# A change to a kernel

A Trainium2 kernel in raw Bass. Each change is traced through the code before it is run; then its result is given, and at the end why.

## The inputs

The reference program's inputs, by name, type and shape:

~~~text
L0_attn_x: float32 [4, 512, 128]
L0_attn_Wq: float32 [128, 128]
L0_attn_bq: float32 [128]
L0_attn_Wk: float32 [128, 128]
L0_attn_bk: float32 [128]
L0_attn_Wv: float32 [128, 128]
L0_attn_bv: float32 [128]
L0_ffn_W_enc: float32 [128, 256]
L0_ffn_b_enc: float32 [256]
L0_ffn_W_s2c: float32 [256, 64]
L0_ffn_b_s2c: float32 [64]
L0_ffn_Wr: float32 [64, 8]
L0_ffn_br: float32 [8]
L0_ffn_W1: float32 [8, 64, 128]
L0_ffn_b1: float32 [8, 128]
L0_ffn_W2: float32 [8, 128, 64]
L0_ffn_b2: float32 [8, 64]
L0_ffn_W_c2s: float32 [64, 256]
L0_ffn_b_c2s: float32 [256]
L0_ffn_W_dec: float32 [256, 128]
L0_ffn_b_dec: float32 [128]
L0_ffn_ln_g: float32 [128]
L0_ffn_ln_b: float32 [128]
~~~

## The kernel

This version passes the check below. Parts that the changes do not touch are left out, as marked.

~~~python
from contextlib import ExitStack
import concourse.bass as bass
from concourse import mybir
ALU = mybir.AluOpType
ACT = mybir.ActivationFunctionType
AX_X = mybir.AxisListType.X
F32 = mybir.dt.float32
BF16 = mybir.dt.bfloat16
# ... lines 9 to 15 stand in the diff
    W_enc, b_enc, W_s2c, b_s2c, Wr, br, W1, b1, W2, b2,
    W_c2s, b_c2s, W_dec, b_dec, ln_g, ln_b,
    out,
):
    B, S, D = x.shape
    H = W_enc.shape[1]
    M = W_s2c.shape[1]
    E = Wr.shape[1]
    EH = W1.shape[2]
    T = S // P
    TH = T // 2
    SH = S // 2
    HC = H // P
# ... lines 29 to 33 left out
    x_dram = x.rearrange("b (p t) d -> b p t d", t=T)
    out_dram = out.rearrange("b (p t) d -> b p t d", t=T)
    gates_dram = [nc.dram_tensor(f"gates{b}", [E, S], F32) for b in range(B)]
    with ExitStack() as ctx:
# ... lines 38 to 41 left out
        def sem(name):
            return ctx.enter_context(nc.semaphore(name))
        ident = sb("ident", [P, P])
        ones = sb("ones", [P, P])
        ones_bf = sb("ones_bf", [P, P], BF16)
# ... lines 47 to 50 left out
        w_qkv = sb("w_qkv", [P, 3, D])
        b_qk = sb("b_qk", [P, 2])
        bv_row = sb("bv_row", [1, D])
# ... lines 54 to 84 left out
        b_dec_stack = sb("b_dec_stack", [P, D], BF16)
        g_all = sb("g_all", [P, D])
        b_all = sb("b_all", [P, D])
        x_in = sb("x_in", [P, B, T, D])
        x_mid = sb("x_mid", [P, B, T, D])
        x_out = sb("x_out", [P, B, T, D])
# ... lines 91 to 122 left out
        z1 = sb("z1", [P, 2, T, D])
        z = sb("z", [P, 2, T, D])
        zn = sb("zn", [P, 2, T, D])
        LN_X, LN_ATT, LN_MID, LN_DEC, LN_Z = range(5)
        HALVES = [(0, TH), (TH, T)]
        def parts(n, b):
            if n in (LN_ATT, LN_MID):
# ... lines 130 to 135 stand in the diff
        stats = sb("stats", [P, 5, 2, T, 6])
        mean_var = sb("mean_var", [P, 5, 2, T, 2])
        eps_term = sb("eps_term", [P, 2, T])
        var_eps = sb("var_eps", [P, 5, 2, T])
        rstd = sb("rstd", [P, 5, 2, T])
# ... lines 141 to 145 left out
        ps_t = psum("ps_t", [P, S])
        ps_a = psum("ps_a", [P, S])
        ps_o = psum("ps_o", [P, 2, S])
        ps_c = psum("ps_c", [P, 2, S])
        def xnT_halves(b):
            return [(ps_a, 0, S)] if b else [(ps_a, 0, SH), (ps_t, SH, S)]
# ... lines 152 to 159 left out
        def logit_banks(b):
            return ps_c if b == 0 else ps_o
        HIDDEN_BANKS = [(ps_s, ps_c, ps_s, ps_c), (ps_s, ps_c, ps_o, ps_s), (ps_o, ps_s, ps_o, ps_s)]
# ... lines 163 to 165 left out
        def spikes2_bank(b, h, c):
            return (ps_s if b == B - 1 and c else ps_c)[:, h, c * SH:(c + 1) * SH]
        def gates_bank(b):
# ... lines 169 to 180 stand in the diff
        d_s2c = sem("d_s2c")
        d_router = sem("d_router")
# ... lines 183 to 197 left out
        g_rstd = [sem(f"g_rstd{n}") for n in range(5)]
        g_mean = sem("g_mean")
        g_out = sem("g_out")
# ... lines 201 to 218 left out
        pe_h = sem("pe_h")
# ... lines 220 to 237 left out
        a_c2s = sem("a_c2s")
        a_dec_square = sem("a_dec_square")
        a_zn = sem("a_zn")
# ... lines 241 to 261 left out
        v_gate = sem("v_gate")
        v_gated = sem("v_gated")
# ... lines 264 to 277 stand in the diff
            for half in range(2):
                sp.dma_start(bias_rows[R_S2C:R_S2C + 1, half * M:(half + 1) * M], row(b_s2c)).then_inc(d_rows, 16)
            sp.dma_start(x_in[:, 1], x_dram[1]).then_inc(d_x[1][0], 16)
            sp.dma_start(w_s2c_raw[:, :, :], W_s2c.rearrange("(c p) m -> p c m", p=P)).then_inc(d_s2c, 16)
            sp.dma_start(w_enc[:, :], W_enc).then_inc(d_enc, 16)
            for half in range(2):
                sp.dma_start(w_r[half * M:(half + 1) * M], Wr).then_inc(d_router, 16)
            sp.dma_start(br_all[:, :], br.partition_broadcast(P)).then_inc(d_router, 16)
            sp.dma_start(w2[:, :, :], W2.rearrange("e h m -> h e m")).then_inc(d_w2, 16)
            sp.dma_start(b2_rows[:, :], b2).then_inc(d_w2, 16)
            sp.dma_start(w_dec_raw[:, :, :], W_dec.rearrange("(c p) d -> p c d", p=P)).then_inc(d_dec, 16)
            sp.dma_start(b_dec_row[:, :], row(b_dec)).then_inc(d_dec, 16)
            for half in range(2):
                sp.dma_start(w1[half * M:(half + 1) * M], W1.rearrange("e m h -> m e h")).then_inc(d_w1, 16)
            sp.dma_start(x_in[:, 2], x_dram[2]).then_inc(d_x[2][0], 16)
            for half in range(2):
                sp.dma_start(w_c2s[half * M:(half + 1) * M], W_c2s).then_inc(d_c2s, 16)
            sp.dma_start(g_all[:, :], ln_g.partition_broadcast(P)).then_inc(d_ln, 16)
            sp.dma_start(b_all[:, :], ln_b.partition_broadcast(P)).then_inc(d_ln, 16)
# ... lines 297 to 306 stand in the diff
                sp.dma_start(gates_dram[b].ap(), gateT[0:E, b % 2]).then_inc(d_gate_out, 16)
                sp.wait_ge(d_gate_out, 16 * (b + 1))
                if b >= 2:
                    sp.wait_ge(v_gated, E * (b - 1))
                for e in range(E):
                    sp.dma_start(gate_all[:, b % 2, e:e + 1],
# ... lines 313 to 319 left out
            sp.wait_ge(d_out, 16 * parts_done(LN_Z, B - 1, 1))
        @block.gpsimd
        def _(pool):
# ... lines 323 to 333 left out
            def inverse_std(n, b, i):
                t0, t1 = parts(n, b)[i]
                part = (slice(None), n, b % 2, slice(t0, t1))
                pool.wait_ge(v_veps[n], parts_done(n, b, i))
# ... lines 338 to 348 stand in the diff
                inverse_std(LN_X, 0, h)
            nc.gpsimd.memset(ones_bf[:, :], 1.0).then_inc(g_ones, 1)
            for h in range(2):
                inverse_std(LN_X, 1, h)
            pool.wait_ge(d_s2c, 16)
            nc.gpsimd.tensor_scalar(w_s2c[:, :, :], w_s2c_raw[:, :, :], 0.5, None, ALU.mult).then_inc(g_s2c, 1)
            nc.gpsimd.memset(b1_diag[:, :, :], 0.0).then_inc(g_zero_rows, 1)
            nc.gpsimd.memset(b_dec_stack[:, :], 0.0).then_inc(g_zero_rows, 1)
# ... lines 357 to 364 left out
            for h in range(2):
                inverse_std(LN_ATT, 1, h)
                inverse_std(LN_MID, 1, h)
            inverse_std(LN_X, 3, 0)
            for b in range(2):
                m = b + 2
                inverse_std(LN_ATT, m, 0)
                inverse_std(LN_MID, m, 0)
                if b >= 1:
# ... lines 374 to 396 stand in the diff
                act.wait_ge(pe_wa, 1)
                nc.scalar.activation(w_a[:, :], ps_c[:, 1, 0:D], ACT.Identity, scale=SCALE / P ** 2).then_inc(a_wa, 1)
            def xnT_out(b):
                for i, (bank, s0, s1) in enumerate(xnT_halves(b)):
# ... lines 401 to 403 left out
                    nc.scalar.activation(xnT[:, b % 2, s0:s1], bank[:, s0:s1], ACT.Identity,
                                         bias=ones[:, 0:1]).then_inc(a_xnT, 1)
            def y_out(b):
                for i, (bank, s0, s1) in enumerate(y_halves(b)):
                    act.wait_ge(pe_y, b + i + (b > 0) + 1)
                    nc.scalar.activation(yT[:, b % 2, s0:s1], bank[:, s0:s1], ACT.Identity).then_inc(a_y, 1)
# ... lines 410 to 413 left out
            def exps(b, t):
                act.wait_ge(v_max, T * b + t + 1)
                nc.scalar.activation(probs[:, b % 2, t], ps_s[:, t % 2], ACT.Exp, bias=neg_max[:, b % 2, t:t + 1],
                                     accum_out=prob_sum[:, b % 2, t:t + 1]).then_inc(a_exp, 1)
# ... lines 418 to 429 left out
            def spike(b, c):
                act.wait_ge(pe_enc, HC * b + c + 1)
                nc.scalar.activation(spikes[:, b % 2, c], enc_bank(b, c), ACT.Tanh,
                                     bias=bias_half[:, c:c + 1], scale=0.5).then_inc(a_enc, 1)
            def cont_out(b):
# ... lines 435 to 437 left out
                nc.scalar.activation(cont[:, b % 2], cont_bank(b)[:, 0:SH], ACT.Identity, bias=b_cont[:, :]).then_inc(a_cont, 1)
# ... lines 439 to 448 left out
            def moe_out(b):
                act.wait_ge(pe_moe, b + 1)
                nc.scalar.activation(moeT[:, b % 2], ps_t[:, 0:SH], ACT.Identity).then_inc(a_moe, 1)
            def spike2(b, c):
                act.wait_ge(pe_c2s, b + 1)
                nc.scalar.activation(spikes2[:, b % 2, c].rearrange("p (h s) -> p h s", h=2),
                                     ps_c[:, :, c * SH:(c + 1) * SH], ACT.Tanh,
                                     bias=bias_half[:, HC + c:HC + c + 1], scale=0.5).then_inc(a_c2s, 1)
            def spike2_last(h, c):
                b = B - 1
                act.wait_ge(pe_c2s, b + c + 1)
                nc.scalar.activation(spikes2[:, b % 2, c, h * SH:(h + 1) * SH], spikes2_bank(b, h, c),
                                     ACT.Tanh, bias=bias_half[:, HC + c:HC + c + 1], scale=0.5).then_inc(a_c2s, 1)
            def dec_square(b, i):
                if b == B - 1:
                    act.wait_ge(pe_dec, parts_done(LN_DEC, b, i))
                else:
                    act.wait_ge(v_z1, parts_done(LN_DEC, b, i))
                for t in range(*parts(LN_DEC, b)[i]):
# ... lines 468 to 489 stand in the diff
            xnT_out(0)
            y_out(0)
            exps(0, 0)
            exps(0, 1)
# ... lines 494 to 516 left out
            spike(0, 0)
            spike(0, 1)
            attn_squares(1, 1)
            xnT_out(2)
# ... lines 521 to 532 stand in the diff
                pT_out(m, 0)
                if b >= 1:
                    second_exp(b)
                exps(m, 2)
                pT_out(m, 1)
                gate_out(b)
                exps(m, 3)
# ... lines 540 to 546 left out
                if b >= 1:
                    dec_square(b - 1, 0)
# ... lines 549 to 551 left out
                hT_out(n)
                spike(n, 0)
# ... lines 554 to 603 stand in the diff
                    pe.wait_ge(a_y, 2)
                elif b == 2:
# ... lines 606 to 612 stand in the diff
                    mm.then_inc(pe_xnT, 1)
            def project_y(b):
                if b == 0:
                    pe.wait_ge(a_wa, 1)
                for i, (bank, s0, s1) in enumerate(y_halves(b)):
                    pe.wait_ge(a_xnT, b + i + (b > 0) + 1)
                    nc.tensor.matmul(bank[:, s0:s1], w_a[:, :], xnT[:, b % 2, s0:s1],
# ... lines 620 to 630 left out
            def scores(b, t):
                if b == 0 and t == 0:
                    pe.wait_ge(a_xnT, 2)
                if b == 0:
                    pe.wait_ge(a_y, t // TH + 1)
# ... lines 636 to 657 left out
            def attend(b, t):
                pe.wait_ge(a_pT, T * b + t + 1)
                if t == 0:
                    pe.wait_ge(a_v, b + 1)
                if b >= 1 and t % TH == 0:
                    pe.wait_ge(v_mid, T * (b - 1) + t + TH)
                if b == B - 1 and t == 0:
                    pe.wait_ge(v_logit, B - 2)
                for k in range(T):
                    mm = nc.tensor.matmul(attn_out(t), probsT[:, b % 2, t, k], v[:, b % 2, k],
                                          start=(k == 0), stop=(k == T - 1))
                if t % TH == TH - 1:
                    mm.then_inc(pe_o, 1)
# ... lines 671 to 702 left out
            def route(b):
                pe.wait_ge(a_cont, b + 1)
                if b == 0:
                    pe.wait_ge(d_router, 48)
                for u in range(TH):
                    for h in range(2):
                        half = slice(h * M, (h + 1) * M)
                        mm = nc.tensor.matmul(logit_banks(b)[:, h, u * E:(u + 1) * E],
                                              cont[half, b % 2, u * P:(u + 1) * P], w_r[half, :], start=True, stop=True)
# ... lines 712 to 717 stand in the diff
            def hidden_pair(b, p):
                if b == 0 and p == 0:
                    pe.wait_ge(d_w1, 32)
                if b < 2:
                    if p == 1:
                        pe.wait_ge(a_gT, b + 1)
                        if b == 1:
                            pe.wait_ge(v_z1, b)
                            pe.wait_ge(a_dec_square, T * b)
                    if p >= 2:
                        pe.wait_ge(v_gated, E * b + 2 * (p - 1))
                elif b == 2:
                    if p == 0:
# ... lines 731 to 737 stand in the diff
                    else:
                        pe.wait_ge(v_gated, E * b + 2)
                else:
                    pe.wait_ge(v_gated, (E * 2 + 6, E * 3, E * 3 + 2, E * 3 + 4)[p])
                for e in range(2 * p, 2 * p + 2):
                    for h in range(2):
                        half = slice(h * M, (h + 1) * M)
                        mm = nc.tensor.matmul(hidden_banks(b, e)[:, h], w1[half, e], cont[half, b % 2],
                                              start=True, stop=True)
                mm.then_inc(pe_h, 1)
            def expert_biases(b):
                pe.wait_ge(a_gT, b + 1)
                if b == 0:
                    pe.wait_ge(v_b2, 1)
# ... lines 752 to 757 stand in the diff
                    nc.tensor.matmul(ps_t[h * M:(h + 1) * M, 0:SH], b2_plus[:, :], gateT[:, b % 2, h * SH:(h + 1) * SH],
                                     start=True, stop=False)
            def expert_out(b, e):
                pe.wait_ge(v_gated, E * b + e + 1)
                for h in range(2):
                    mm = nc.tensor.matmul(ps_t[h * M:(h + 1) * M, 0:SH], w2[:, e], gated[:, e, h * SH:(h + 1) * SH],
# ... lines 764 to 766 left out
            def to_spikes(b):
                pe.wait_ge(a_moe, b + 1)
# ... lines 769 to 775 stand in the diff
                        half = slice(h * M, (h + 1) * M)
# ... lines 777 to 780 left out
            def decode(b, t):
                if b == 0 and t == 0:
# ... lines 783 to 798 stand in the diff
            project_v(0)
# ... lines 800 to 808 stand in the diff
            turn_probs(0, 2)
            attend(0, 1)
            pe.wait_ge(g_s2c, 1)
            for h in range(2):
                for c in range(HC):
                    mm = nc.tensor.matmul(ps_c[h * M:(h + 1) * M, 1, 0:1], w_s2c[:, c], ones[:, 0:1],
# ... lines 815 to 830 left out
            nc.tensor.matmul(ps_c[:, 0, 0:D], ones[0:1, :], b_dec_mid0[:, :], start=False, stop=True).then_inc(pe_bdec, 1)
# ... lines 832 to 853 left out
            for b in range(2):
# ... lines 855 to 858 left out
                if b >= 1:
                    decode(b - 1, 0)
                    decode(b - 1, 1)
                attend(m, 0)
# ... lines 863 to 881 stand in the diff
                expert_biases(b)
                expert_out(b, 0)
                expert_out(b, 1)
                hidden_pair(b, 2)
                expert_out(b, 2)
                expert_out(b, 3)
                hidden_pair(b, 3)
# ... lines 889 to 899 left out
                to_spikes(b)
# ... lines 901 to 916 stand in the diff
            hidden_pair(2, 3)
# ... lines 918 to 921 left out
            hidden_pair(3, 0)
# ... lines 923 to 938 left out
            for h in range(2):
                pe.wait_ge(a_c2s, HC * (B - 1) + HC * (h + 1))
# ... lines 941 to 943 left out
        def _(dve):
            def statistics(n, b, i, source):
                t0, t1 = parts(n, b)[i]
                part = slice(t0, t1)
                for t in range(t0, t1):
                    nc.vector.bn_stats(stats[:, n, b % 2, t], source(t)).then_inc(v_stats[n], 1)
                for t in range(t0, t1):
                    dve.wait_ge(v_stats[n], T * b + t + 1)
                    nc.vector.bn_aggr(mean_var[:, n, b % 2, t], stats[:, n, b % 2, t]).then_inc(v_mv[n], 1)
                dve.wait_ge(v_mv[n], T * b + t1)
                nc.vector.tensor_scalar(var_eps[:, n, b % 2, part], mean_var[:, n, b % 2, part, 1], EPS, None,
                                        ALU.add).then_inc(v_veps[n], 1)
            def normed(n, b, i, source, result, done):
                t0, t1 = parts(n, b)[i]
                dve.wait_ge(g_rstd[n], parts_done(n, b, i))
                for t in range(t0, t1):
                    nc.vector.tensor_scalar(result(t), source(t), mean_var[:, n, b % 2, t, 0:1], inv(n, b, t),
# ... lines 961 to 970 stand in the diff
            def row_max(b, t):
# ... lines 972 to 974 left out
            def attn_var(b, h):
                dve.wait_ge(a_exp, T * b + TH * (h + 1))
                part = slice(TH * h, TH * (h + 1))
                nc.vector.scalar_tensor_tensor(eps_term[:, b % 2, part], prob_sum[:, b % 2, part], EPS,
                                               prob_sum[:, b % 2, part], ALU.mult, ALU.mult).then_inc(v_epst, 1)
                dve.wait_ge(v_epst, 2 * b + h + 1)
                dve.wait_ge(a_square, T * b + TH * (h + 1))
                nc.vector.scalar_tensor_tensor(var_eps[:, LN_ATT, b % 2, part], square_sum[:, b % 2, part], 1.0 / D,
                                               eps_term[:, b % 2, part], ALU.mult,
                                               ALU.add).then_inc(v_veps[LN_ATT], 1)
            def mid_stats(b, h):
                dve.wait_ge(g_rstd[LN_ATT], parts_done(LN_ATT, b, h))
                for t in range(TH * h, TH * (h + 1)):
                    nc.vector.scalar_tensor_tensor(x_mid[:, b, t], attn_out(t), inv(LN_ATT, b, t), x_in[:, b, t],
                                                   ALU.mult, ALU.add).then_inc(v_mid, 1)
                dve.wait_ge(v_mid, T * b + TH * (h + 1))
# ... lines 991 to 993 left out
            def router_top(b):
                i = b % 2
                dve.wait_ge(pe_logit, b + 1)
                if b == 0:
                    dve.wait_ge(d_router, 48)
                nc.vector.tensor_tensor(logits[:, i].rearrange("p (r u) e -> p r u e", r=2),
                                        logit_banks(b)[:, :, 0:2 * E].rearrange("p r (u e) -> p r u e", u=2),
                                        br_all[:, :].unsqueeze(1).unsqueeze(1).to_broadcast([P, 2, 2, E]),
                                        ALU.add).then_inc(v_logit, 1)
                dve.wait_ge(v_logit, b + 1)
                for t in range(T):
                    nc.vector.max(top[:, i, t], logits[:, i, t]).then_inc(v_top, 1)
# ... lines 1006 to 1011 stand in the diff
                i = b % 2
                def wide(w):
                    return w[:, i].unsqueeze(2).to_broadcast([P, T, E])
                count = 9 * b
                if b == 0:
                    dve.wait_ge(g_const, 10)
                dve.wait_ge(v_topno, T * (b + 1))
                for pick, j in ((pick1, 0), (pick2, 1)):
                    nc.vector.tensor_tensor(pick[:, i], expert_no[:, :].unsqueeze(1).to_broadcast([P, T, E]),
                                            top_no[:, i, :, j:j + 1].to_broadcast([P, T, E]),
                                            ALU.is_equal).then_inc(v_gate, 1)
                dve.wait_ge(a_e2, b + 1)
                nc.vector.tensor_scalar(e_sum[:, i], e2[:, i], 1.0, None, ALU.add).then_inc(v_gate, 1)
                dve.wait_ge(v_gate, count + 3)
                nc.vector.reciprocal(w_first[:, i], e_sum[:, i]).then_inc(v_gate, 1)
                dve.wait_ge(v_gate, count + 4)
                nc.vector.tensor_tensor(w_second[:, i], e2[:, i], w_first[:, i], ALU.mult).then_inc(v_gate, 1)
                nc.vector.tensor_tensor(pick1[:, i], pick1[:, i], wide(w_first), ALU.mult).then_inc(v_gate, 1)
                dve.wait_ge(v_gate, count + 5)
                nc.vector.tensor_tensor(pick2[:, i], pick2[:, i], wide(w_second), ALU.mult).then_inc(v_gate, 1)
# ... lines 1032 to 1038 stand in the diff
                nc.vector.scalar_tensor_tensor(token_halves(gated[:, e]), hidden_banks(b, e), b1_minus[:, e:e + 1],
                                               token_halves(gate_all[:, b % 2, e]),
                                               ALU.max, ALU.mult).then_inc(v_gated, 1)
            def dec_scale(b, i):
                t0, t1 = parts(LN_DEC, b)[i]
                if b == B - 1:
                    dve.wait_ge(a_dec_square, T * b + t1)
                else:
# ... lines 1047 to 1054 stand in the diff
                t0, t1 = parts(LN_DEC, b)[i]
                dve.wait_ge(a_dec_square, T * b + t1)
                nc.vector.tensor_scalar(var_eps[:, LN_DEC, b % 2, t0:t1], dec_square_sum[:, b % 2, t0:t1], 1.0 / D, EPS,
                                        ALU.mult, ALU.add).then_inc(v_veps[LN_DEC], 1)
            def z_stats(b, i):
                dve.wait_ge(g_rstd[LN_DEC], parts_done(LN_DEC, b, i))
                dve.wait_ge(v_z1, parts_done(LN_DEC, b, i))
                t0, t1 = parts(LN_Z, b)[i]
                for t in range(t0, t1):
                    nc.vector.scalar_tensor_tensor(z[:, b % 2, t], z1[:, b % 2, t], inv(LN_DEC, b, t), b_all[:, :],
                                                   ALU.mult, ALU.add).then_inc(v_z, 1)
                dve.wait_ge(v_z, T * b + t1)
                statistics(LN_Z, b, i, lambda t: z[:, b % 2, t])
            def z_means(b, i):
# ... lines 1069 to 1082 stand in the diff
            dve.wait_ge(v_wv, 1)
# ... lines 1084 to 1092 stand in the diff
            dve.wait_ge(v_bias, 1)
            nc.vector.tensor_scalar(bias_half[:, 0:HC], bias_cols[:, R_ENC:R_ENC + HC], 0.5, None,
                                    ALU.mult).then_inc(v_bias2, 1)
            nc.vector.tensor_scalar(bias_half[:, HC:2 * HC], bias_cols[:, R_C2S:R_C2S + HC], 0.5, None,
                                    ALU.mult).then_inc(v_bias2, 1)
# ... lines 1098 to 1112 left out
            for c in range(HC):
                nc.vector.tensor_scalar(w_dec[:, c], w_dec_raw[:, c], dec_mean[:, c, 0:1], 0.5, ALU.subtract,
                                        ALU.mult).then_inc(v_wdec, 1)
            nc.vector.tensor_scalar(b_dec_mid0[:, :], b_dec_row[:, :], dec_mean[0:1, HC, 0:1], None,
                                    ALU.subtract).then_inc(v_wdec, 1)
            dve.wait_ge(pe_bcont, 1)
            nc.vector.tensor_tensor(b_cont[:, :], ps_c[:, 1, 0:1], bias_cols[:, R_S2C:R_S2C + 1], ALU.add).then_inc(
# ... lines 1120 to 1133 left out
            nc.vector.tensor_copy(b_dec_sum[:, :], ps_c[:, 0, 0:D]).then_inc(v_bdec, 1)
            dve.wait_ge(pe_b2, 1)
            dve.wait_ge(g_zero_rows, 3)
            nc.vector.tensor_tensor(b2_plus[0:E, :], ps_c[0:E, 1, 0:M], b2_rows[:, :], ALU.add).then_inc(v_b2, 1)
# ... lines 1138 to 1142 left out
            nc.vector.tensor_tensor(b_dec_rest[:, :], b_dec_sum[:, :], b_dec_hi[:, :], ALU.subtract).then_inc(v_bdec, 1)
# ... lines 1144 to 1146 left out
            nc.vector.tensor_copy(b_dec_stack[0:1], b_dec_hi[0:1]).then_inc(v_bdec, 1)
            nc.vector.tensor_copy(b_dec_stack[32:33], b_dec_mid[32:33]).then_inc(v_bdec, 1)
            nc.vector.tensor_tensor(b_dec_stack[64:65], b_dec_rest[64:65], b_dec_mid[64:65], ALU.subtract).then_inc(
                v_bdec, 1)
            attn_var(1, 1)
            mid_norm(1, 0)
            mid_stats(1, 1)
# ... lines 1154 to 1159 stand in the diff
            x_stats(3)
            row_max(2, 3)
            x_norm(3)
            for b in range(2):
# ... lines 1164 to 1169 stand in the diff
                    dec_scale(b - 1, 0)
                attn_var(m, 0)
                mid_stats(m, 0)
                if b >= 1:
                    dec_var(b - 1, 0)
# ... lines 1175 to 1179 left out
                gate_hidden(b, 2)
                gate_hidden(b, 3)
                mid_norm(m, 1)
                for e in range(4, E):
                    gate_hidden(b, e)
                if m + 1 < B:
# ... lines 1186 to 1210 stand in the diff
            z_stats(B - 1, 0)
            z_means(B - 1, 0)
# ... lines 1213 to 1220 stand in the diff
        "L0_ffn_ln_g", "L0_ffn_ln_b"]
def kernel(**inputs):
# ... lines 1223 to 1237 left out
~~~

## The check

Each version is built for the chip and then run in the instruction-level simulator with its race detector on. The run must end, and the outputs must be finite and agree with the reference within bounds. A version can fail by a data race, a semaphore race, a deadlock, NaN or inf, wrong values, a read of memory that it has not written, or a refusal by the build. The simulator fills memory that was never written with NaN and refuses most reads of bytes that still belong to an earlier tile. The race detector takes semaphore waits and drains, with what follows from them, as order. Queue order serves between TensorE's matmuls and transposes, except in the row-tile case below; on another engine it does not order a compute instruction's write after an earlier compute instruction's read, whatever the distance. It also counts as data races, when nothing orders them, two engines on one PSUM bank and 32-partition quadrant, reads included; two matmuls from different row tiles of one tiling mode into one bank and quadrant; and two Pool instructions in which different Q7 cores both read or both write the same 16 partitions, the cores being counted from each operand's start partition. A wait on an engine's compute instruction covers its earlier compute instructions. Most reads of SBUF or PSUM bytes last written under another tensor's name are refused, padding included.

## Change 1, to the kernel above

~~~diff
--- before.py
+++ after.py
@@ -9,7 +9,7 @@
 U32 = mybir.dt.uint32
 P = 128
 EPS = 1e-5
-WARM_UP = 9
+WARM_UP = 7
 def attention_moe_block(
     nc: bass.Bass,
     x, Wq, bq, Wk, bk, Wv, bv,
@@ -130,6 +130,8 @@
                 return HALVES
             if n == LN_X:
                 return HALVES if b < 2 else [(0, T)]
+            if n == LN_DEC and b == 1:
+                return HALVES
             return HALVES if b == B - 1 else [(0, T)]
         def parts_done(n, b, i):
             return sum(len(parts(n, k)) for k in range(b)) + i + 1
@@ -169,12 +171,15 @@
             return ps_a if b == B - 1 else ps_c[:, 1]
         def token_halves(ap):
             return ap.rearrange("p (h s) -> p h s", h=2)
+        def decoded_bank(b, t):
+            if b == B - 1:
+                return ps_a if t >= TH else ps_t
+            return ps_t if b == 1 and t < TH else ps_c[:, 0]
         def decoded(b, t):
-            if b == B - 1 and t >= TH:
-                return ps_a[:, t * P:(t + 1) * P]
-            return (ps_t if b == B - 1 else ps_c[:, 0])[:, t * P:(t + 1) * P]
+            return decoded_bank(b, t)[:, t * P:(t + 1) * P]
         d_x = [[sem(f"d_x{b}{i}") for i in range(1 if b else 2)] for b in range(B)]
         d_qk = sem("d_qk")
+        d_qk_bias = sem("d_qk_bias")
         d_wv = sem("d_wv")
         d_rows = sem("d_rows")
         d_enc = sem("d_enc")
@@ -264,14 +269,18 @@
         v_z1 = sem("v_z1")
         v_z = sem("v_z")
         v_mean = sem("v_mean")
+        v_zn = sem("v_zn")
         v_out = sem("v_out")
         block = ctx.enter_context(nc.Block())
         @block.sync
         def _(sp):
             def row(vec, n=1):
                 return vec.rearrange("(a d) -> a d", a=n)
-            for i, (t0, t1) in enumerate(HALVES):
-                sp.dma_start(x_in[:, 0, t0:t1], x_dram[0, :, t0:t1]).then_inc(d_x[0][i], 16)
+            sp.dma_start(x_in[:, 0, 0:TH], x_dram[0, :, 0:TH]).then_inc(d_x[0][0], 16)
+            sp.dma_start(w_qkv[:, 0], Wq).then_inc(d_qk, 16)
+            sp.dma_start(x_in[:, 0, TH:T], x_dram[0, :, TH:T]).then_inc(d_x[0][1], 16)
+            sp.dma_start(w_qkv[:, 2], Wv).then_inc(d_wv, 16)
+            sp.dma_start(bv_row[:, :], row(bv)).then_inc(d_wv, 16)
             sp.dma_start(bias_rows[R_ENC:R_ENC + HC, :], row(b_enc, HC)).then_inc(d_rows, 16)
             sp.dma_start(bias_rows[R_C2S:R_C2S + HC, :], row(b_c2s, HC)).then_inc(d_rows, 16)
             sp.dma_start(bias_rows[R_B1:R_B1 + E, :], b1).then_inc(d_rows, 16)
@@ -297,10 +306,10 @@
             sp.dma_start(x_in[:, 3], x_dram[3]).then_inc(d_x[3][0], 16)
             def store(b, i):
                 t0, t1 = parts(LN_Z, b)[i]
-                if b < B - 1:
-                    sp.wait_ge(g_out, b + 1)
+                if b == 1:
+                    sp.wait_ge(g_out, 1)
                 else:
-                    sp.wait_ge(v_out, t1)
+                    sp.wait_ge(v_out, T * (b // 2) + t1 + (T if b == B - 1 else 0))
                 sp.dma_start(out_dram[b, :, t0:t1], x_out[:, b, t0:t1]).then_inc(d_out, 16)
             for b in range(B):
                 sp.wait_ge(a_gT, b + 1)
@@ -338,11 +347,11 @@
                 nc.gpsimd.tensor_tensor(rstd[part], var_eps[part], minus_half[:, t0:t1], ALU.pow).then_inc(g_rstd[n], 1)
             def minus_means(b):
                 pool.wait_ge(g_rstd[LN_Z], b + 1)
-                pool.wait_ge(v_mean, b + 1)
+                pool.wait_ge(v_mean, 1)
                 nc.gpsimd.tensor_tensor(mean_rstd[:, b % 2], minus_mean[:, b % 2], rstd[:, LN_Z, b % 2],
                                         ALU.mult).then_inc(g_mean, 1)
             def z_add(b):
-                pool.wait_ge(a_zn, T * (b + 1))
+                pool.wait_ge(a_zn, T)
                 nc.gpsimd.tensor_tensor(x_out[:, b], zn[:, b % 2], x_mid[:, b], ALU.add).then_inc(g_out, 1)
             pool.wait_ge(g_const, 1)
             for h in range(2):
@@ -374,23 +383,23 @@
                     inverse_std(LN_DEC, b - 1, 0)
                 inverse_std(LN_ATT, m, 1)
                 inverse_std(LN_MID, m, 1)
-            for b in range(3):
-                if b >= 1:
-                    inverse_std(LN_DEC, b, 0)
-                inverse_std(LN_Z, b, 0)
-                minus_means(b)
-                if b < 2:
-                    z_add(b)
+            inverse_std(LN_Z, 0, 0)
+            inverse_std(LN_DEC, 1, 0)
+            inverse_std(LN_DEC, 1, 1)
+            inverse_std(LN_Z, 1, 0)
+            minus_means(1)
+            z_add(1)
+            inverse_std(LN_DEC, 2, 0)
+            inverse_std(LN_Z, 2, 0)
             inverse_std(LN_DEC, B - 1, 0)
             inverse_std(LN_DEC, B - 1, 1)
-            z_add(2)
             inverse_std(LN_Z, B - 1, 0)
             inverse_std(LN_Z, B - 1, 1)
         @block.scalar
         def _(act):
             def w_out():
                 act.wait_ge(pe_wqk, 1)
-                act.wait_ge(d_qk, 64)
+                act.wait_ge(d_qk_bias, 32)
                 for i in range(2):
                     nc.scalar.activation(w_qkT[:, i], ps_c[:, 0, i * D:(i + 1) * D], ACT.Identity,
                                          bias=b_qk[:, i:i + 1], scale=float(P)).then_inc(a_wqk, 1)
@@ -468,22 +477,19 @@
                     nc.scalar.activation(dec_squares[:, b % 2, t], decoded(b, t), ACT.Square,
                                          accum_out=dec_square_sum[:, b % 2, t:t + 1]).then_inc(a_dec_square, 1)
             def z_norm(b):
-                act.wait_ge(g_mean, b + 1)
+                act.wait_ge(g_mean, 1)
                 act.wait_ge(g_rstd[LN_Z], b + 1)
                 for t in range(T):
                     nc.scalar.activation(zn[:, b % 2, t], z[:, b % 2, t], ACT.Identity, bias=mean_rstd[:, b % 2, t:t + 1],
                                          scale=rstd[:, LN_Z, b % 2, t:t + 1]).then_inc(a_zn, 1)
             def z_centre(h):
-                act.wait_ge(v_mean, B + h)
+                act.wait_ge(v_mean, h + 2)
                 for t in range(*HALVES[h]):
                     nc.scalar.activation(zn[:, (B - 1) % 2, t], z[:, (B - 1) % 2, t], ACT.Identity,
                                          bias=minus_mean[:, (B - 1) % 2, t:t + 1]).then_inc(a_zn, 1)
-            for i, weight in enumerate((Wq, Wk)):
-                act.dma_start(w_qkv[:, i], weight).then_inc(d_qk, 16)
             for i, bias in enumerate((bq, bk)):
-                act.dma_start(b_qk[:, i:i + 1], bias.rearrange("(d a) -> d a", a=1)).then_inc(d_qk, 16)
-            act.dma_start(w_qkv[:, 2], Wv).then_inc(d_wv, 16)
-            act.dma_start(bv_row[:, :], bv.rearrange("(a d) -> a d", a=1)).then_inc(d_wv, 16)
+                act.dma_start(b_qk[:, i:i + 1], bias.rearrange("(d a) -> d a", a=1)).then_inc(d_qk_bias, 16)
+            act.dma_start(w_qkv[:, 1], Wk).then_inc(d_qk, 16)
             act.wait_ge(g_warm, 1)
             nc.scalar.activation(warm[:, :], warm[:, :], ACT.Exp).then_inc(a_warm, 1)
             w_out()
@@ -521,12 +527,13 @@
             cont_out(0)
             y_out(2)
             second_exp(0)
+            exps(2, 0)
             values_out(2)
             for b in range(2):
                 n, m = b + 1, b + 2
                 more = m + 1 < B
-                exps(m, 0)
                 if b >= 1:
+                    exps(m, 0)
                     for c in range(HC):
                         spike2(b - 1, c)
                 exps(m, 1)
@@ -554,50 +561,51 @@
                 spike(n, 1)
                 moe_out(b)
                 cont_out(n)
-            for c in range(HC):
-                spike2(1, c)
+            spike2(1, 0)
             hT_out(3)
             second_exp(2)
-            z_norm(0)
+            spike2(1, 1)
+            spike(3, 0)
+            spike(3, 1)
             gate_out(2)
             dec_square(1, 0)
-            spike(3, 0)
-            spike(3, 1)
             cont_out(3)
+            dec_square(1, 1)
             second_exp(3)
             gate_out(3)
-            z_norm(1)
             moe_out(2)
             for c in range(HC):
                 spike2(2, c)
+            z_norm(1)
             dec_square(2, 0)
             moe_out(3)
             for h in range(2):
                 for c in range(HC):
                     spike2_last(h, c)
-            z_norm(2)
             for h in range(2):
                 dec_square(B - 1, h)
             for h in range(2):
                 z_centre(h)
         @block.tensor
         def _(pe):
-            def fold_weights():
+            def fold_qk():
                 pe.wait_ge(g_centre, 2)
-                pe.wait_ge(d_qk, 64)
+                pe.wait_ge(d_qk, 32)
                 for i in range(2):
                     mm = nc.tensor.matmul(ps_c[:, 0, i * D:(i + 1) * D], w_qkv[:, i], centre[:, :],
                                           start=True, stop=True)
                 mm.then_inc(pe_wqk, 1)
+            def fold_v():
                 pe.wait_ge(d_wv, 32)
                 nc.tensor.matmul(ps_s[:, 1, 0:D], centre[:, :], w_qkv[:, 2], start=True, stop=False)
                 nc.tensor.matmul(ps_s[:, 1, 0:D], inv_row[:, :], bv_row[:, :], start=False, stop=True).then_inc(pe_wv, 1)
+            def fold_a():
                 pe.wait_ge(a_wqk, 2)
                 nc.tensor.matmul(ps_c[:, 1, 0:D], w_qkT[:, 0], w_qkT[:, 1], start=True, stop=True).then_inc(pe_wa, 1)
             def warm_up(count):
                 for _ in range(count):
                     nc.tensor.matmul(ps_t[:, :], zeros[:, 0:P], zeros[:, :], start=True, stop=True)
-            def turn_x(b):
+            def turn_x(b, i=0):
                 if b == 0:
                     pe.wait_ge(g_const, 2)
                 elif b == 1:
@@ -606,7 +614,7 @@
                     pe.wait_ge(a_hT, 1)
                 else:
                     pe.wait_ge(a_v, 3)
-                for bank, s0, s1 in xnT_halves(b):
+                for bank, s0, s1 in xnT_halves(b)[i:i + 1]:
                     for t in range(s0 // P, s1 // P):
                         pe.wait_ge(v_xn, T * b + t + 1)
                         mm = nc.tensor.transpose(bank[:, t * P:(t + 1) * P], xn[:, b % 2, t], ident[:, :])
@@ -712,6 +720,8 @@
                 mm.then_inc(pe_logit, 1)
             def turn_gates(b):
                 pe.wait_ge(v_gate, 9 * (b + 1))
+                if b == 2:
+                    pe.wait_ge(a_c2s, HC * b)
                 for t in range(T):
                     mm = nc.tensor.transpose(gates_bank(b)[0:E, t * P:(t + 1) * P], gate[:, b % 2, t], ident[:, :])
                 mm.then_inc(pe_gT, 1)
@@ -731,7 +741,7 @@
                         pe.wait_ge(v_gated, E + 6)
                     elif p == 1:
                         pe.wait_ge(a_gT, b + 1)
-                        pe.wait_ge(v_z1, b)
+                        pe.wait_ge(v_z1, parts_done(LN_DEC, 1, 1))
                         pe.wait_ge(a_dec_square, T * b)
                     elif p == 2:
                         pe.wait_ge(v_logit, B)
@@ -752,6 +762,9 @@
                     pe.wait_ge(d_w2, 32)
                 if b + 2 < B:
                     pe.wait_ge(a_pT, T * (b + 3))
+                elif b == 2:
+                    pe.wait_ge(v_z1, parts_done(LN_DEC, 1, 0))
+                    pe.wait_ge(a_dec_square, T + TH)
                 else:
                     pe.wait_ge(a_moe, b)
                 for h in range(2):
@@ -769,7 +782,7 @@
                 if b == 0:
                     pe.wait_ge(d_c2s, 32)
                 if b == B - 1:
-                    pe.wait_ge(v_z1, b)
+                    pe.wait_ge(v_z1, parts_done(LN_DEC, b - 1, 0))
                     pe.wait_ge(a_dec_square, T * b)
                 for c in range(HC):
                     for h in range(2):
@@ -783,16 +796,24 @@
                     pe.wait_ge(v_bdec, 7)
                 if b < B - 1 and t == 0:
                     pe.wait_ge(a_c2s, HC * (b + 1))
-                nc.tensor.matmul(decoded(b, t), ones_bf[:, :], b_dec_stack[:, :], start=True, stop=False)
+                last = any(t == t1 - 1 for _, t1 in parts(LN_DEC, b))
+                for t0, t1 in parts(LN_DEC, b):
+                    if t == t0:
+                        nc.tensor.matmul(decoded_bank(b, t)[:, t0 * P:t1 * P].rearrange("p (t d) -> p t d", d=D),
+                                         ones_bf[:, :], b_dec_stack[:, :].unsqueeze(1).to_broadcast([P, t1 - t0, D]),
+                                         start=True, stop=False)
                 for c in range(HC):
                     mm = nc.tensor.matmul(decoded(b, t), spikes2[:, b % 2, c, t * P:(t + 1) * P], w_dec[:, c],
-                                          start=False, stop=(c == HC - 1))
-                if any(t == t1 - 1 for _, t1 in parts(LN_DEC, b)):
+                                          start=False, stop=(last and c == HC - 1))
+                if last:
                     mm.then_inc(pe_dec, 1)
             pe.wait_ge(v_zeros, 1)
             warm_up(WARM_UP)
-            fold_weights()
-            turn_x(0)
+            fold_qk()
+            fold_a()
+            turn_x(0, 0)
+            fold_v()
+            turn_x(0, 1)
             project_y(0)
             scores(0, 0)
             scores(0, 1)
@@ -800,9 +821,9 @@
             pe.wait_ge(d_rows, 16 * 5)
             nc.tensor.transpose(ps_c[:, 0, 0:ROWS], bias_rows[:, :], ident[0:ROWS, 0:ROWS]).then_inc(pe_bias, 1)
             turn_probs(0, 0)
-            turn_x(1)
             scores(0, 2)
             turn_probs(0, 1)
+            turn_x(1)
             attend(0, 0)
             project_y(1)
             scores(0, 3)
@@ -863,19 +884,22 @@
                 turn_probs(m, 1)
                 turn_gates(b)
                 scores(m, 3)
-                if b >= 1:
-                    decode(b - 1, 2)
-                    decode(b - 1, 3)
                 attend(m, 1)
                 turn_probs(m, 2)
                 if more:
                     turn_x(m + 1)
+                if b >= 1:
+                    decode(b - 1, 2)
+                    decode(b - 1, 3)
                 attend(m, 2)
                 turn_probs(m, 3)
                 if more:
                     project_y(m + 1)
-                attend(m, 3)
-                hidden_pair(b, 0)
+                    attend(m, 3)
+                    hidden_pair(b, 0)
+                else:
+                    hidden_pair(b, 0)
+                    attend(m, 3)
                 hidden_pair(b, 1)
                 if more:
                     project_v(m + 1)
@@ -901,16 +925,18 @@
                 route(n)
             turn_h(3)
             hidden_pair(2, 0)
-            for t in range(T):
-                decode(1, t)
-            turn_gates(2)
             encode(3, 0)
             encode(3, 1)
+            turn_gates(2)
+            decode(1, 0)
+            decode(1, 1)
             to_cont(3)
+            decode(1, 2)
+            decode(1, 3)
+            route(3)
+            hidden_pair(2, 2)
             hidden_pair(2, 1)
-            route(3)
             expert_biases(2)
-            hidden_pair(2, 2)
             turn_gates(3)
             expert_out(2, 0)
             expert_out(2, 1)
@@ -961,10 +987,9 @@
                                             ALU.subtract, ALU.mult).then_inc(done, 1)
             def inv(n, b, t):
                 return rstd[:, n, b % 2, t:t + 1]
-            def x_stats(b):
-                for i in range(len(parts(LN_X, b))):
-                    dve.wait_ge(d_x[b][0 if b else i], 16)
-                    statistics(LN_X, b, i, lambda t: x_in[:, b, t])
+            def x_stats(b, i=0):
+                dve.wait_ge(d_x[b][0 if b else i], 16)
+                statistics(LN_X, b, i, lambda t: x_in[:, b, t])
             def x_norm(b):
                 for i in range(len(parts(LN_X, b))):
                     normed(LN_X, b, i, lambda t: x_in[:, b, t], lambda t: xn[:, b % 2, t], v_xn)
@@ -1006,6 +1031,8 @@
                 dve.wait_ge(v_top, T * (b + 1))
                 nc.vector.tensor_tensor(top_diff[:, i], top[:, i, :, 1], top[:, i, :, 0],
                                         ALU.subtract).then_inc(v_diff, 1)
+            def router_index(b):
+                i = b % 2
                 for t in range(T):
                     nc.vector.max_index(top_no[:, i, t], top[:, i, t], logits[:, i, t]).then_inc(v_topno, 1)
             def router_gates(b):
@@ -1032,7 +1059,8 @@
                 dve.wait_ge(v_gate, count + 7)
                 nc.vector.tensor_tensor(gate[:, i], pick1[:, i], pick2[:, i], ALU.add).then_inc(v_gate, 2)
             def gate_hidden(b, e):
-                dve.wait_ge(pe_h, E // 2 * b + e // 2 + 1)
+                pair = (0, 2, 1, 3)[e // 2] if b == 2 else e // 2
+                dve.wait_ge(pe_h, E // 2 * b + pair + 1)
                 dve.wait_ge(d_gate_in[b % 2][e], 16 * (b // 2 + 1))
                 if e == 0 and b >= 1:
                     dve.wait_ge(pe_moe, b)
@@ -1047,8 +1075,8 @@
                     dve.wait_ge(pe_dec, parts_done(LN_DEC, b, i))
                 if b == 0:
                     dve.wait_ge(d_ln, 32)
-                bank = (ps_a if b == B - 1 and i else ps_t)[:, :] if b == B - 1 else ps_c[:, 0]
-                nc.vector.tensor_tensor(z1[:, b % 2, t0:t1], bank[:, t0 * P:t1 * P].rearrange("p (t d) -> p t d", d=D),
+                nc.vector.tensor_tensor(z1[:, b % 2, t0:t1],
+                                        decoded_bank(b, t0)[:, t0 * P:t1 * P].rearrange("p (t d) -> p t d", d=D),
                                         g_all[:, :].unsqueeze(1).to_broadcast([P, t1 - t0, D]),
                                         ALU.mult).then_inc(v_z1, 1)
             def dec_var(b, i):
@@ -1069,14 +1097,22 @@
                 t0, t1 = parts(LN_Z, b)[i]
                 nc.vector.tensor_scalar(minus_mean[:, b % 2, t0:t1], mean_var[:, LN_Z, b % 2, t0:t1, 0], -1.0, None,
                                         ALU.mult).then_inc(v_mean, 1)
-            def z_add(i):
-                dve.wait_ge(g_rstd[LN_Z], parts_done(LN_Z, B - 1, i))
-                for t in range(*parts(LN_Z, B - 1)[i]):
-                    dve.wait_ge(a_zn, T * (B - 1) + t + 1)
-                    nc.vector.scalar_tensor_tensor(x_out[:, B - 1, t], zn[:, (B - 1) % 2, t], inv(LN_Z, B - 1, t),
-                                                   x_mid[:, B - 1, t], ALU.mult, ALU.add).then_inc(v_out, 1)
+            def z_centre(b):
+                for t in range(T):
+                    nc.vector.tensor_scalar(zn[:, b % 2, t], z[:, b % 2, t], mean_var[:, LN_Z, b % 2, t, 0:1], None,
+                                            ALU.subtract).then_inc(v_zn, 1)
+            def z_add(b, i):
+                dve.wait_ge(g_rstd[LN_Z], parts_done(LN_Z, b, i))
+                for t in range(*parts(LN_Z, b)[i]):
+                    if b < B - 1:
+                        dve.wait_ge(v_zn, T * (b // 2) + t + 1)
+                    else:
+                        dve.wait_ge(a_zn, T + t + 1)
+                    nc.vector.scalar_tensor_tensor(x_out[:, b, t], zn[:, b % 2, t], inv(LN_Z, b, t),
+                                                   x_mid[:, b, t], ALU.mult, ALU.add).then_inc(v_out, 1)
             nc.vector.memset(zeros[:, :], 0.0).then_inc(v_zeros, 1)
-            x_stats(0)
+            x_stats(0, 0)
+            x_stats(0, 1)
             x_norm(0)
             dve.wait_ge(pe_wv, 1)
             nc.vector.bn_stats(wv_stats[:, :], ps_s[:, 1, 0:D]).then_inc(v_wv, 1)
@@ -1084,9 +1120,10 @@
             nc.vector.bn_aggr(wv_mean[:, :], wv_stats[:, :]).then_inc(v_wv, 1)
             dve.wait_ge(v_wv, 2)
             nc.vector.tensor_scalar(wv[:, :], ps_s[:, 1, 0:D], wv_mean[:, 0:1], None, ALU.subtract).then_inc(v_wv, 1)
-            x_stats(1)
+            x_stats(1, 0)
             row_max(0, 0)
             row_max(0, 1)
+            x_stats(1, 1)
             x_norm(1)
             dve.wait_ge(pe_bias, 1)
             nc.vector.tensor_copy(bias_cols[:, :], ps_c[:, 0, 0:ROWS]).then_inc(v_bias, 1)
@@ -1154,6 +1191,7 @@
             router_top(0)
             row_max(2, 0)
             row_max(2, 1)
+            router_index(0)
             router_gates(0)
             mid_norm(1, 1)
             row_max(2, 2)
@@ -1164,6 +1202,7 @@
                 m = b + 2
                 if b >= 1:
                     router_top(b)
+                    router_index(b)
                     row_max(m, 2)
                     router_gates(b)
                     row_max(m, 3)
@@ -1186,25 +1225,35 @@
                     row_max(m + 1, 0)
                     row_max(m + 1, 1)
             z_stats(0, 0)
-            z_means(0, 0)
             router_top(2)
+            router_index(2)
             router_gates(2)
+            z_centre(0)
+            z_add(0, 0)
             dec_scale(1, 0)
+            dec_scale(1, 1)
+            router_top(3)
+            router_index(3)
+            router_gates(3)
+            for e in range(4):
+                gate_hidden(2, e)
             dec_var(1, 0)
+            dec_var(1, 1)
+            for e in range(4, E):
+                gate_hidden(2, e)
             z_stats(1, 0)
             z_means(1, 0)
-            router_top(3)
-            router_gates(3)
-            for e in range(E):
-                gate_hidden(2, e)
-            gate_hidden(3, 0)
-            gate_hidden(3, 1)
+            for e in range(4):
+                gate_hidden(3, e)
             dec_scale(2, 0)
-            for e in range(2, E):
-                gate_hidden(3, e)
+            gate_hidden(3, 4)
+            gate_hidden(3, 5)
             dec_var(2, 0)
+            gate_hidden(3, 6)
+            gate_hidden(3, 7)
             z_stats(2, 0)
-            z_means(2, 0)
+            z_centre(2)
+            z_add(2, 0)
             dec_var(B - 1, 0)
             dec_scale(B - 1, 0)
             dec_var(B - 1, 1)
@@ -1213,8 +1262,8 @@
             dec_scale(B - 1, 1)
             z_stats(B - 1, 1)
             z_means(B - 1, 1)
-            z_add(0)
-            z_add(1)
+            z_add(B - 1, 0)
+            z_add(B - 1, 1)
 _INS = ["L0_attn_x", "L0_attn_Wq", "L0_attn_bq", "L0_attn_Wk", "L0_attn_bk", "L0_attn_Wv", "L0_attn_bv",
         "L0_ffn_W_enc", "L0_ffn_b_enc", "L0_ffn_W_s2c", "L0_ffn_b_s2c", "L0_ffn_Wr", "L0_ffn_br", "L0_ffn_W1",
         "L0_ffn_b1", "L0_ffn_W2", "L0_ffn_b2", "L0_ffn_W_c2s", "L0_ffn_b_c2s", "L0_ffn_W_dec", "L0_ffn_b_dec",
~~~

### Trace

1. Hunks in diff order.
- `WARM_UP` goes 9 to 7. `parts` gives LN_DEC b=1 two halves; LN_Z b=1 keeps `[(0, T)]`.
- `decoded_bank`: b=1 uses ps_t for t<TH, ps_c[:, 0] after. New semaphores d_qk_bias and v_zn.
- SP/ACT: the Wq, Wv and bv loads move to SP; Wk and the biases stay on ACT.
- `store`: b=1 waits g_out; the others wait v_out.
- Pool: the tail is rewritten with two LN_DEC steps for b=1; only z_add(1) and minus_means(1) remain.
- ACT: z_norm only for b=1; z_centre thresholds change; exps(2,0) moves; the tail is reordered.
- PE: fold split in three, turn_x by half, one wide bias matmul in `decode`, reordered pairs and decodes, new waits in turn_gates and expert_biases.
- DVE: x_stats by half, router_index split off, gate_hidden pair map, z_centre and z_add(b, i), reordered tail.

2. Load semaphores. d_qk gets 16 from SP (Wq) and 16 from ACT (Wk); `pe.wait_ge(d_qk, 32)` needs both. d_qk_bias is 32 from two bias loads, and d_wv is 32 from Wv and bv. Each wait is the full total, so no partial count can satisfy it.

3. Fold order. fold_a waits a_wqk 2; `w_out` produces it after pe_wqk and d_qk_bias, both available before turn_x. DVE reaches `dve.wait_ge(pe_wv, 1)` after x_norm(0), and fold_v's own wait is only d_wv, behind fold_a and turn_x(0, 0), which needs x_norm(0). No cycle appears here. The ACT lines around exps(0, 1), against which the moved turn_x(1) would be judged, are left out.

4. Wide bias matmul. For b=0, t=0 the output is 4 x 128 = 512 fp32, one bank, with a rhs broadcast [P, 4, 128]. start=True clears the bank's bits and sets them on all columns; each later start=False matmul adds. For b=1 and b=3 a half is 256 columns at t=0 and t=2, in separate banks. Between decode(0,1) and decode(0,2), turn_gates(1) writes ps_c[:, 1], another bank. The values come out right.

5. Does ps_t conflict at decode(1,0)? moe_out(1) reads ps_t earlier on ACT than spike2(1,1), and decode waits `a_c2s, HC * (b + 1)` = 4, which covers it. Next, expert_biases(2) waits v_z1 ≥ parts_done(LN_DEC,1,0) = 2 and a_dec_square ≥ 6, so both readers of half 0 are finished.

6. Pair order for b=2. PE issues pairs 0, 2, 1, 3; the map `(0, 2, 1, 3)[e // 2]` gives pe_h counts 9, 11, 10, 12 for pairs 0..3, which matches. hidden_pair(2,1) waits v_z1 3 and a_dec_square 8, so both halves of decode 1 have been read.

7. Could the tail deadlock? hidden_pair(2,2) needs v_logit 4. That needs route(3), so cont_out(3), which follows dec_square(1,0) and therefore dec_scale(1,0). dec_scale(1,0) needs decode(1,1), issued before to_cont(3). dec_square(1,1) and dec_scale(1,1) follow decode(1,3), which precedes route(3). The chain runs forward on the printed lines.

8. hidden_pair(1,0) now precedes attend(3,3) and overwrites ps_s. The a_pT wait of attend no longer precedes it, but turn_probs(3,3) precedes it and consumes probs from exps(3,3). Its wait line is left out, so this stays as far as the print goes.

9. New output counts. v_out is 4 after b=0, 8 after b=2, 10 and 12 in b=3; `store` waits 4, 8, 10, 12. a_zn is 4 after z_norm(1), then 5..8. v_mean is 1, 2, 3. zn[:, 0] is rewritten by z_centre(2) after z_add(0) read it; router_top(3) in between waits on a later DVE increment, which covers that read. For zn[:, 1], ACT's z_centre follows v_mean 2, which follows LN_DEC of b=3 on Pool, after Pool's z_add(1).

10. LN_DEC halves against LN_Z. Do all users count the new split? dec_scale(1,0/1) raises v_z1 to 2 and 3; dec_var(1,0/1) raises v_veps[LN_DEC] to 2 and 3; Pool's inverse_std(LN_DEC,1,0/1) raises g_rstd[LN_DEC] to 2 and 3. `z_stats` is not in the diff: `dve.wait_ge(g_rstd[LN_DEC], parts_done(LN_DEC, b, i))`. For z_stats(1, 0) that is 1 + 0 + 1 = 2. Its loop then runs `parts(LN_Z, b)[i]` = (0, 4) and reads `inv(LN_DEC, b, t)` for t = 0..3. Columns 2 and 3 of rstd[:, LN_DEC, 1] are written by the second Pool instruction, whose count is 3.

11. Does another wait order that read? After dec_var(1,1), DVE runs gate_hidden(2, 4..7). Those wait pe_h, whose PE pairs wait on DVE and ACT; and d_gate_in[0][e], from SP's gate DMAs for b=2, which follow a_gT, d_gate_out and v_gated. The Pool instruction itself waits v_veps 3 from dec_var(1,1), so no earlier wait can cover it, and no later printed one returns from Pool. ACT's z_norm(1), which waits on Pool, is downstream of z_stats(1). The v_z1 half of the same undercount (2, not 3) is harmless: DVE's own later router_top(3) wait covers dec_scale(1,1).

12. How much slack hides it? Four gate_hidden instructions stand between, so Pool has probably finished and the values may come out right. Likely timing is not order: the Trainium skill's architecture page says engines run in parallel and synchronise only through semaphores. The detector therefore sees a Pool write and a DVE read of rstd[:, LN_DEC, 1, 2:4] with nothing between them.

13. b=3 for comparison: LN_DEC and LN_Z both use HALVES, giving waits 5 and 6. For b=2 the wait is 4, the full total. Only b=1 is short.

14. Weighing: the unordered read in z_stats(1, 0) holds on every schedule, and no value or count fault was found ahead of it. The unseen ACT lines near turn_x(1) leave a small deadlock chance. The forecast is a data race on rstd between Pool and DVE.

Verdict before the run: it fails with a data race (chance of passing: 4 in 100).

### Result

The version failed with a data race.

~~~text
RaceCondition: Single-core race (core 0)
READ(rstd) without proper synchronization with prior op WRITE(rstd) which is Pool instruction #53, but this READ is only synchronized with Pool instructions through #52.
Prior Instruction I-219 :  PL TensorTensor wait:S[v_veps3]>=3 out=[dt.float32@rstd_set+30:[[40, 128], [1, 2]]] in=[dt.float32@var_eps_set+30:[[40, 128], [1, 2]], dt.float32@minus_half_set+2:[[4, 128], [1, 2]]] op=AluOpType.pow  update:S[g_rstd3]++1
Current Instruction I-1762 : DVE TensorScalarPtr out=[dt.float32@z_set+768:[[1024, 128], [1, 128]]] in=[dt.float32@z1_set+768:[[1024, 128], [1, 128]], dt.float32@rstd_set+30:[[40, 128], [1, 1]], dt.float32@b_all_set:[[128, 128], [1, 128]]] op0=AluOpType.mult reverse0=False op1=AluOpType.add reverse1=False apply_transpose=False is_tensor_scalar_addr=False is_scalar_tensor_tensor=True is_tensor_tensor_scan=False negate_second_output=False  update:S[v_z]++1
~~~

## Trying a fix

Step 10 found this fault: Pool I-219 raises `g_rstd3` to 3 for columns `rstd_set+30`, and DVE I-1762 reads +30 after a wait for 2. `z_stats` must count through the last LN_DEC part; its `v_z1` wait has the same slip.

~~~diff
--- before.py
+++ after.py
@@ -1086,6 +1086,7 @@
                                         ALU.mult, ALU.add).then_inc(v_veps[LN_DEC], 1)
             def z_stats(b, i):
-                dve.wait_ge(g_rstd[LN_DEC], parts_done(LN_DEC, b, i))
-                dve.wait_ge(v_z1, parts_done(LN_DEC, b, i))
+                dec_i = i + len(parts(LN_DEC, b)) - len(parts(LN_Z, b))
+                dve.wait_ge(g_rstd[LN_DEC], parts_done(LN_DEC, b, dec_i))
+                dve.wait_ge(v_z1, parts_done(LN_DEC, b, dec_i))
                 t0, t1 = parts(LN_Z, b)[i]
                 for t in range(t0, t1):
~~~

Both waits become 3 for b=1 and stay 1, 4, 5 and 6 elsewhere. The third Pool step needs only `dec_var(1, 1)`, which DVE issues before `z_stats(1, 0)`, and `dec_scale(1, 1)` is earlier too, so no new deadlock appears. The risk is a second fault that this one hid, perhaps in the reordered tail or where left-out lines fix a bank; the printed counts recount well, so passing is likely. Chance of passing: 84 in 100.

The patched version passed the check.

The pass shows that the new waits suffice and that nothing deadlocks in the simulator; the patched version was not run on a chip. The patch cures the fault. It gives up an overlap: t = 0 and 1 need just count 2, yet also wait for the second Pool half. The `v_z1` change adds no order, by step 11. "needs only `dec_var(1, 1)`" is too strong: Pool's queue also puts `inverse_std(LN_Z, 0, 0)` first.

## Why change 1 failed

The rule that decides the case is the Trainium skill's, that engines synchronise only through semaphores. In the passing kernel LN_DEC of b = 1 was one part, so count 2 meant all four columns. A chip could read columns that Pool has not yet written for b = 1. The work between makes this a matter of timing, and it was not run on a chip.

The trace in hindsight. The forecast was right. Step 10 decided it, and step 11 ruled out another covering wait. The result settles step 12's doubt: program distance gave no order.

Recounted: `pe_h` 9, 11, 10, 12 and `v_out` 4, 8, 10, 12 hold, as do the LN_DEC waits 4 for b = 2, and 5 and 6 for b = 3.

Steps 3 and 8 rested on left-out lines: the ACT order near `turn_x(1)`, and the indexing of `hidden_banks`, so ps_s in step 8 is an assumption. The patched version passed, so in the simulator neither doubt was a fault. Step 11 rightly called the lower `v_z1` count harmless.

To carry over. When a change splits one stage's work into more parts, check every wait that counts those parts but is indexed by another stage's part number, and compare the count with the last column the reader touches.
